# A change to a kernel

A Trainium2 kernel in raw Bass for eight cores. Each change is traced through the code before it is run; then its result is given, and at the end why.

## The inputs

From the reference program:

~~~python
kernel_name = 'mk_seq_preln_d1_jaxref_2048_0dc755'
~~~

The reference program's inputs, by name, type and shape, before any split over the cores:

~~~text
L0_attn_x: float32 [2, 4096, 2048]
L0_attn_wq: float32 [2048, 2048]
L0_attn_wk: float32 [2048, 512]
L0_attn_wv: float32 [2048, 512]
L0_attn_wo: float32 [2048, 2048]
L0_ffn_w_gate: float32 [8192, 2048]
L0_ffn_w_up: float32 [8192, 2048]
L0_ffn_w_down: float32 [2048, 8192]
~~~

## The kernel

This version passes the check below. Parts that the changes do not touch are left out, as marked.

~~~python
import numpy as np
from contextlib import ExitStack
import concourse.bass as bass
import concourse.mybir as mybir
from concourse.bass_utils import run_bass_kernel_spmd
from concourse.alu_op_type import AluOpType as OP
F32 = mybir.dt.float32
BF16 = mybir.dt.bfloat16
F16 = mybir.dt.float16
I32 = mybir.dt.int32
AF = mybir.ActivationFunctionType
AX = mybir.AxisListType.X
B, T, DM = 2, 4096, 2048
H, KVH, HD = 16, 4, 128
NCORE = 4
NTOK = T // NCORE
FI = 8192
SCALE = float(1.0 / np.sqrt(np.float32(HD)))
NEG = -1.0e30
EPS = 1e-5
JOBS = ([("K", 0), ("V", 0), ("K", 1), ("V", 1)]
        + [("Q", hb, t) for hb in range(4) for t in range(2)]
        + [(kv, t) for t in range(2, 8) for kv in ("K", "V")])
NJ = len(JOBS)
# ... lines 25 to 30 left out
    def sums(n):
        nonlocal n_abs
        n = min(n, 128 - n_abs)
        n_abs += n
        return [("A", n_abs - n + i) for i in range(n)]
# ... lines 36 to 40 left out
        elif j in (2, 3, 4, 6, 8):
            it = sums(8)
        elif j in (5, 7, 9):
# ... lines 44 to 52 left out
SIZES = (8, 1, 7, 2, 6, 3, 5, 4)
SIZES_B = (5, 4, 6, 3, 7, 2, 8, 1)
UNITS = [(g, nb - 1) for g in range(4) for nb in (SIZES if g % 2 == 0 else SIZES_B)]
NU = len(UNITS)
RING = 40
S_END = [sum(4 * (i + 1) for _, i in UNITS[:n + 1]) for n in range(NU)]
LEAD = 6
def s_begin(n):
    return S_END[n - 1] if n else 0
def exp_pieces(nb):
    return [(0, nb)] if nb <= 4 else [(0, (nb + 1) // 2), ((nb + 1) // 2, nb)]
X_END = [sum(4 * len(exp_pieces(i + 1)) for _, i in UNITS[:n + 1]) for n in range(NU)]
def x_begin(n):
    return X_END[n - 1] if n else 0
# ... lines 67 to 73 left out
        last = S_END[min(n + 1, NU - 1)]
# ... lines 75 to 81 left out
ORDER = list(attention_order())
N_STEP = 4 * sum(i + 1 for _, i in UNITS)
LAG = 2
def build_nc():
    nc = bass.Bass("TRN2", target_bir_lowering=False)
    ctx = ExitStack()
    def din(name, shape, dt=F32):
        return nc.dram_tensor(name, shape, dt, kind="ExternalInput").ap()
    def dtmp(name, shape, dt=F32):
        return nc.dram_tensor(name, shape, dt, kind="Internal").ap()
# ... lines 92 to 97 left out
    d_wg = din("wg", [64 * 128, 2048])
    d_wu = din("wu", [64 * 128, 2048])
# ... lines 100 to 103 left out
    d_out = nc.dram_tensor("out", [NTOK, DM], F32, kind="ExternalOutput").ap()
# ... lines 105 to 109 left out
    d_o = dtmp("o_sp", [8 * 128, 4096], BF16)
    d_x1 = dtmp("x1_sp", [NTOK, DM])
    d_xs = dtmp("xs_sp", [8, 128])
    d_h = dtmp("h_sp", [64 * 128, NTOK])
    d_rq = dtmp("rq_sp", [8, 128])
    TE, VE, SE, SY, GP = nc.tensor, nc.vector, nc.scalar, nc.sync, nc.gpsimd
    def sem(name):
        return ctx.enter_context(nc.semaphore(name))
    def sems(name, n):
        return [sem(f"{name}{i}") for i in range(n)]
    def sb(c, name, cols, dt):
        return c.enter_context(nc.sbuf_tensor(name, [128, cols], dt))
    def ps(c, name, cols, dt):
        return c.enter_context(nc.psum_tensor(name, [128, cols], dt))
    bar_s = sem("bar")
    bars = [0]
    def bar():
        bars[0] += 1
        for eng in (TE, VE, SE, GP, SY):
            eng.drain().then_inc(bar_s, 1)
        for eng in (TE, VE, SE, GP, SY):
            eng.wait_ge(bar_s, 5 * bars[0])
    cst_in, eps_set = sem("cst_in"), sem("eps_set")
    raw_in = sems("raw_in", 4)
    r_done, x_ctr, x_hi, x_lo = sem("r_done"), sem("x_ctr"), sem("x_hi"), sem("x_lo")
    w_hi, w_lo, wq_mm = sem("w_hi"), sem("w_lo"), sem("wq_mm")
    abs_done = sem("abs_done")
    st_var, st_std, st_set, st_out, mean_in, rstd_in = sem("st_var"), sem("st_std"), sem("st_set"), sem("st_out"), sem("mean_in"), sem("rstd_in")
    job_mm, ev_f, ev_hi, ev_lo = sem("job_mm"), sem("ev_f"), sem("ev_hi"), sem("ev_lo")
    ev_st = sems("ev_st", 2)
    k_in, v_in, q_in = sems("k_in", 2), sems("v_in", 2), sems("q_in", 4)
    ab_in = sems("ab_in", 2)
    a_s, a_ev, a_bias, a_exp, a_t = sem("a_s"), sem("a_ev"), sem("a_bias"), sem("a_exp"), sem("a_t")
    a_h, a_l, a_pv = sem("a_h"), sem("a_l"), sem("a_pv")
    a_den, den_out, den_in = sem("a_den"), sem("den_out"), sems("den_in", 2)
    o_f, o_hi, o_lo, o_st = sem("o_f"), sem("o_hi"), sem("o_lo"), sems("o_st", 2)
    ot_in, wo_in, wo_hi, wo_lo = sems("ot_in", 2), sems("wo_in", 4), sem("wo_hi"), sem("wo_lo")
    xr_in, op_mm, op_ev, x1_st = sems("xr_in", 2), sem("op_mm"), sem("op_ev"), sems("x1_st", 2)
    xn_set, xq_set, xq_h, xq_t, xq_ev, xs_st = (sem("xn_set"), sem("xq_set"), sem("xq_h"), sem("xq_t"),
                                                sem("xq_ev"), sem("xs_st"))
    sc_in, sc_mm, sc_set, xs_in = sem("sc_in"), sem("sc_mm"), sem("sc_set"), sem("xs_in")
    o_var, o_std = sem("o_var"), sem("o_std")
    fw_in, fw_r, fw_q = sems("fw_in", 4), sem("fw_r"), sem("fw_q")
    g_mm, u_mm, g_sc, g_si, h_set, h_max = (sem("g_mm"), sem("u_mm"), sem("g_sc"), sem("g_si"),
                                            sem("h_set"), sem("h_max"))
    h_abs = sem("h_abs")
    h_st = sems("h_st", 3)
    m_tr, m_set, rq_st, rq_in = sem("m_tr"), sem("m_set"), sem("rq_st"), sem("rq_in")
    hr_in, hq_r, hq_set = sems("hr_in", 4), sem("hq_r"), sem("hq_set")
    dw_in, dw_r, dw_q, dw_mm = sems("dw_in", 3), sem("dw_r"), sem("dw_q"), sem("dw_mm")
    d_mm, d_ev = sem("d_mm"), sem("d_ev")
    xd_in, out_st = sems("xd_in", 4), sems("out_st", 4)
    wacc = sb(ctx, "wacc", 192, F32)
    ones = sb(ctx, "ones", 128, F32)
    id16 = sb(ctx, "id16_s", 128, F16)
    id32 = sb(ctx, "id32_s", 128, F32)
    wsc = sb(ctx, "wsc", 16, F32)
    xsc = sb(ctx, "xsc", 8, F32)
    dsc = sb(ctx, "dsc", 16, F32)
    epst = sb(ctx, "epst", 1, F32)
    SY.dma_start(out=id32[:, :], in_=d_id32).then_inc(cst_in, 16)
    SY.dma_start(out=id16[:, :], in_=d_id16).then_inc(cst_in, 16)
    VE.memset(ones[:, :], 1.0)
    VE.memset(epst[:, :], EPS).then_inc(eps_set, 1)
    SE.wait_ge(eps_set, 1)
    abs_src = [d[r * 128:(r + 1) * 128, :] for d in (d_wg, d_wu, d_wd) for r in range(64)]
    pctx = ExitStack()
    wkh = sb(pctx, "wkh", 16 * 512, BF16)
    wkl = sb(pctx, "wkl", 16 * 512, BF16)
    wvh = sb(pctx, "wvh", 16 * 512, BF16)
    wvl = sb(pctx, "wvl", 16 * 512, BF16)
    wqh = sb(pctx, "wqh", 16 * 512, BF16)
    wql = sb(pctx, "wql", 16 * 512, BF16)
    xh = sb(pctx, "xh", 2 * 16 * 512, BF16)
    xl = sb(pctx, "xl", 2 * 16 * 512, BF16)
    raw = sb(pctx, "raw", 4 * 2048, F32)
    mbc = sb(pctx, "mbc", 512, F32)
    rbc = sb(pctx, "rbc", 2 * 512, F32)
    evf = sb(pctx, "evf", 512, F32)
    evb = sb(pctx, "evb", 2 * 1024, BF16)
    bn6 = sb(pctx, "bn6", 96, F32)
    stat = sb(pctx, "stat", 64, F32)
    pj = [ps(pctx, f"pj{i}", 512, F32) for i in range(8)]
    ITEMS = job_items()
    WB = [(d_wk, 0, wkh, wkl), (d_wv, 0, wvh, wvl)] + [(d_wq, 4 * hb, wqh, wql) for hb in range(4)]
    nth = {}
# ... lines 196 to 205 left out
    def rslot(it):
        n = ring_no[it]
        return raw[:, (n % 4) * 2048:(n % 4 + 1) * 2048]
    def raw_count(it):
        return 16 * (ring_no[it] // 4 + 1)
    def xcols(t, q):
        c = (t % 2) * 8192 + q * 2048
        return slice(c, c + 2048)
    def last_job(t):
        return max(j for j, job in enumerate(JOBS) if job[-1] == t)
    def p_steps():
        for li, lst in enumerate(ITEMS):
            j = li - 2
            ev = [("E", j, e) for e in range(4)] if j >= 0 else []
            for it in lst:
                yield it
                if ev:
                    yield ev.pop(0)
            for it in ev:
                yield it
        for e in range(4):
            yield ("E", NJ - 1, e)
    def p_sync():
        for it in p_steps():
            if it[0] == "S":
                t = it[1]
                SY.wait_ge(st_set, t + 1)
                for v in range(2):
                    SY.dma_start(out=d_st[2 * t + v, :].rearrange("(s p) -> p s", p=128),
                                 in_=stat[:, 8 * t:8 * t + 8].rearrange("p (s v) -> p v s", v=2)[:, v, :],
                                 allow_slow_non_contiguous=True).then_inc(st_out, 16)
                SY.wait_ge(st_out, 32 * (t + 1))
                if t:
# ... lines 239 to 248 left out
            if it[0] == "E":
# ... lines 250 to 255 left out
                if job[0] == "K":
                    SY.dma_start(out=d_k[e * 128:(e + 1) * 128, :].rearrange("p (l c) -> p l c", l=2)[
                        :, :, t * 512:(t + 1) * 512],
                        in_=src.rearrange("p (l c) -> p l c", l=2)).then_inc(ev_st[n % 2], 16)
                elif job[0] == "Q":
                    for l in range(2):
# ... lines 262 to 266 left out
                else:
                    r0 = t * 512 + e * 128
                    SY.dma_start(out=d_v.rearrange("(g r) c -> r g c", g=4)[r0:r0 + 128],
                                 in_=src.rearrange("p (g c) -> p g c", g=4)).then_inc(ev_st[n % 2], 16)
                continue
            n = ring_no[it]
# ... lines 273 to 291 left out
            else:
                src = abs_src[it[1]]
            SY.dma_start(out=rslot(it), in_=src).then_inc(raw_in[n % 4], 16)
    def variances(t):
        return stat[:, 8 * t:8 * t + 8].rearrange("p (s v) -> p v s", v=2)[:, 1, :]
    def ev_waits(j, n):
        total = 0
        for r in range(n % 2, n, 2):
            total += 32 if JOBS[r // 4][0] == "Q" else 16
        return total
    def p_dve():
        for it in p_steps():
            if it[0] == "R":
# ... lines 305 to 307 left out
                for c in range(4):
                    last = VE.bn_stats(bn6[:, 24 * s + 6 * c:24 * s + 6 * (c + 1)], sl[:, 512 * c:512 * (c + 1)])
                last.then_inc(r_done, 1)
                if s == 3:
                    VE.drain()
                    for i in range(4):
                        last = VE.bn_aggr(stat[:, 8 * t + 2 * i:8 * t + 2 * i + 2], bn6[:, 24 * i:24 * (i + 1)])
                    last.then_inc(st_var, 1)
            elif it[0] == "S":
                VE.wait_ge(st_std, it[1] + 1)
                VE.reciprocal(variances(it[1]), variances(it[1])).then_inc(st_set, 1)
            elif it[0] == "X":
# ... lines 320 to 323 left out
                VE.tensor_tensor(sl, sl, mbc[:, :].unsqueeze(1).broadcast_to([128, 4, 512]),
                                 op=OP.subtract).then_inc(x_ctr, 1)
            elif it[0] == "W":
                i, q = it[1:]
                hi, lo = WB[i][2:]
                VE.wait_ge(w_hi, nth[it] + 1)
                VE.tensor_tensor(lo[:, q * 2048:(q + 1) * 2048], rslot(it), hi[:, q * 2048:(q + 1) * 2048],
                                 op=OP.subtract).then_inc(w_lo, 1)
            elif it[0] == "E":
                j, e = it[1:]
# ... lines 334 to 341 left out
                if job[0] == "V":
                    VE.wait_ge(st_set, t + 1)
                    VE.tensor_scalar(dst, bank[:, :], stat[:, 8 * t + 2 * e + 1:8 * t + 2 * e + 2], None,
                                     op0=OP.mult).then_inc(ev_f, 1)
                    continue
                VE.wait_ge(rstd_in, 16 * (t + 1))
                rb = rbc[:, (t % 2) * 512:(t % 2 + 1) * 512]
                if job[0] == "K":
                    VE.tensor_tensor(dst, bank[:, :], rb, op=OP.mult).then_inc(ev_f, 1)
                else:
                    VE.scalar_tensor_tensor(dst, bank[:, :], SCALE, rb, op0=OP.mult, op1=OP.mult).then_inc(ev_f, 1)
    def halves(j, n):
        full = evb[:, (n % 2) * 1024:(n % 2 + 1) * 1024]
        if JOBS[j][0] == "V":
            v = full.rearrange("p (g l c) -> p l g c", g=4, l=2)
            return v[:, 0], v[:, 1]
        return full[:, 0:512], full[:, 512:1024]
    def evf_view(j, n):
        f = evf[:, :]
        return f.rearrange("p (g c) -> p g c", g=4) if JOBS[j][0] == "V" else f
    def p_act():
        for it in p_steps():
# ... lines 364 to 366 left out
            elif it[0] == "X":
                t, q = it[1:]
                SE.wait_ge(x_ctr, nth[it] + 1)
                if t >= 2 and q == 0:
                    SE.wait_ge(job_mm, 4 * (last_job(t - 2) + 1))
                SE.copy(xh[:, xcols(t, q)], rslot(it)).then_inc(x_hi, 1)
            elif it[0] == "W":
                i, q = it[1:]
# ... lines 375 to 378 left out
                elif i >= 3:
                    SE.wait_ge(job_mm, 4 * (JOBS.index(("Q", i - 3, 1)) + 1))
                SE.copy(hi[:, q * 2048:(q + 1) * 2048], rslot(it)).then_inc(w_hi, 1)
            elif it[0] == "A":
                SE.wait_ge(raw_in[ring_no[it] % 4], raw_count(it))
                SE.activation(rslot(it), rslot(it), AF.Abs, accum_out=wacc[:, it[1]:it[1] + 1]).then_inc(abs_done, 1)
            elif it[0] == "E":
                j, e = it[1:]
                n = 4 * j + e
                SE.wait_ge(ev_f, n + 1)
                if n >= 2:
                    SE.wait_ge(ev_st[n % 2], ev_waits(j, n))
                SE.copy(halves(j, n)[0], evf_view(j, n)).then_inc(ev_hi, 1)
    def p_pool():
        for it in p_steps():
            if it[0] == "X":
                t, q = it[1:]
                GP.wait_ge(x_hi, nth[it] + 1)
                GP.tensor_tensor(xl[:, xcols(t, q)], rslot(it), xh[:, xcols(t, q)], op=OP.subtract).then_inc(x_lo, 1)
            elif it[0] == "E":
                j, e = it[1:]
                n = 4 * j + e
                GP.wait_ge(ev_hi, n + 1)
                hi, lo = halves(j, n)
                GP.tensor_tensor(lo, evf_view(j, n), hi, op=OP.subtract).then_inc(ev_lo, 1)
    def p_pe():
        for j, job in enumerate(JOBS):
# ... lines 406 to 409 left out
            for k in range(16):
# ... lines 411 to 415 left out
                for e in range(4):
# ... lines 417 to 431 left out
                    if k == 15:
                        last.then_inc(job_mm, 1)
                    elif k % 4 == 3 and e == 3 and job[0] == "Q" and t == 1:
                        last.then_inc(wq_mm, 1)
    VE.wait_ge(cst_in, 32)
    TE.wait_ge(cst_in, 32)
# ... lines 438 to 464 left out
    def s_cols(n, h, b0, b1):
        nb = UNITS[n][1] + 1
        base = 0 if n % 2 == 0 else RING - 4 * nb
        return slice((base + h * nb + b0) * 512, (base + h * nb + b1) * 512)
    def t_end(n):
        return 4 * sum(i + 1 for _, i in UNITS[:n + 1])
    def q_load(n):
        g, i = UNITS[n]
        if n >= 4:
            SY.wait_ge(a_s, S_END[n - 4])
        SY.dma_start(out=qt[:, (n % 4) * 1024:(n % 4 + 1) * 1024],
                     in_=d_q[(g * 8 + i) * 128:(g * 8 + i + 1) * 128, :]).then_inc(q_in[n % 4], 16)
    def kv_load(g):
        if g >= 2:
            SY.wait_ge(a_s, S_END[8 * (g - 1) - 1])
        SY.dma_start(out=kt[:, (g % 2) * 8192:(g % 2 + 1) * 8192],
                     in_=d_k[g * 128:(g + 1) * 128, :]).then_inc(k_in[g % 2], 16)
        if g >= 2:
            SY.wait_ge(a_pv, t_end(8 * (g - 1) - 1))
        for c in range(4):
            r0 = g * T + c * 1024
            SY.dma_start(out=vt[c * 32:(c + 1) * 32, (g % 2) * 8192:(g % 2 + 1) * 8192].rearrange(
                "p (m c) -> p m c", m=32),
                in_=d_v[r0:r0 + 1024, :].rearrange("(m w) c -> w m c", w=32)).then_inc(v_in[g % 2], 16)
    def a_sync():
        SY.dma_start(out=mask[:, :], in_=d_mask).then_inc(cst_in, 16)
# ... lines 491 to 495 left out
        for n in range(NU):
            g = UNITS[n][0]
            SY.wait_ge(a_den, n + 1)
            SY.dma_start(out=d_rd[n, :].rearrange("(h p) -> p h", p=128),
                         in_=rden[:, (n % 2) * 8 + 4:(n % 2) * 8 + 8],
                         allow_slow_non_contiguous=True).then_inc(den_out, 16)
            SY.wait_ge(den_out, 16 * (n + 1))
            if n >= 2:
# ... lines 504 to 515 left out
    def o_store(n):
        g, i = UNITS[n]
        SY.wait_ge(o_lo, n + 1)
        SY.dma_start(out=d_o[i * 128:(i + 1) * 128, :].rearrange("p (l c) -> p l c", l=2)[
            :, :, g * 512:(g + 1) * 512],
            in_=ob[:, (n % 2) * 1024:(n % 2 + 1) * 1024].rearrange("p (l c) -> p l c", l=2)
        ).then_inc(o_st[n % 2], 16)
    def trim(n, b, c):
        return 32 * c if b == UNITS[n][1] else 0
    def a_pe():
        def scores(s, n, h, b):
# ... lines 527 to 540 left out
            TE.matmul(out, qh, kl, start=False, stop=False)
            TE.matmul(out, ql, kh, start=False, stop=True).then_inc(a_s, 1)
        def turn(m, n, b, c):
            g, i = UNITS[n]
            if b == 0 and c == 0:
                TE.wait_ge(a_exp, X_END[n])
            if m >= 3:
                TE.wait_ge(a_l, m - 2)
            for h in range(4):
                src = sring[:, s_cols(n, h, b, b + 1)][:, 128 * c:128 * (c + 1)]
                last = TE.transpose(t_ps[m % 3][:, h * 128:(h + 1) * 128], src, id32[:, :])
            last.then_inc(a_t, 1)
        def values(m, n, b, c):
            g, i = UNITS[n]
# ... lines 555 to 568 left out
            TE.matmul(out, vh, pl, start=False, stop=False)
            TE.matmul(out, vl, ph, start=False, stop=end).then_inc(a_pv, 1)
        TE.wait_ge(cst_in, 48)
        done = []
# ... lines 573 to 582 left out
    def a_dve():
        def take(s, n, h, b):
# ... lines 585 to 590 left out
            if b == i:
                VE.tensor_tensor(dst, s_ps[s % 3][:, :], mask[:, :], op=OP.add).then_inc(a_ev, 1)
                VE.wait_ge(a_ev, s + 1)
                VE.tensor_scalar(dst, dst, 1.0, NEG, op0=OP.mult, op1=OP.max, accum_out=cmx[:, mc:mc + 1])
                VE.drain()
                m0 = mc - i
                VE.tensor_reduce(nbias[:, (n % 2) * 4 + h:(n % 2) * 4 + h + 1], cmx[:, m0:m0 + i + 1], axis=AX,
                                 op=OP.max, negate=True).then_inc(a_bias, 1)
            else:
                VE.tensor_scalar(dst, s_ps[s % 3][:, :], 1.0, NEG, op0=OP.mult, op1=OP.max,
                                 accum_out=cmx[:, mc:mc + 1]).then_inc(a_ev, 1)
        def low(m, n, b, c):
            r = trim(n, b, c)
            pc = (m % 4) * 1024
            VE.wait_ge(a_h, m + 1)
            VE.tensor_tensor(ptb[:, pc + 512:pc + 1024].rearrange("p (h q) -> p h q", h=4)[:, :, r:],
                             t_ps[m % 3][:, :].rearrange("p (h q) -> p h q", h=4)[:, :, r:],
                             ptb[:, pc:pc + 512].rearrange("p (h q) -> p h q", h=4)[:, :, r:],
                             op=OP.subtract).then_inc(a_l, 1)
        def sums(n):
            g, i = UNITS[n]
# ... lines 612 to 622 left out
        def out_scale(n):
            VE.wait_ge(a_pv, t_end(n))
            VE.wait_ge(den_in[n % 2], 16 * (n // 2 + 1))
            if n >= 2:
                VE.wait_ge(o_lo, n - 1)
            VE.tensor_tensor(of[:, (n % 2) * 512:(n % 2 + 1) * 512], o_ps[n % 2][:, :],
                             dbc[:, (n % 2) * 512:(n % 2 + 1) * 512], op=OP.mult).then_inc(o_f, 1)
        VE.wait_ge(cst_in, 48)
        done = []
# ... lines 632 to 645 left out
    def a_act():
        n_ab = [0]
        def high(m, n, b, c):
            r = trim(n, b, c)
            pc = (m % 4) * 1024
            SE.wait_ge(a_t, m + 1)
            if m >= 4:
                SE.wait_ge(a_pv, m - 3)
            SE.copy(ptb[:, pc:pc + 512].rearrange("p (h q) -> p h q", h=4)[:, :, r:],
                    t_ps[m % 3][:, :].rearrange("p (h q) -> p h q", h=4)[:, :, r:]).then_inc(a_h, 1)
        def expo(n, h, piece):
            g, i = UNITS[n]
            b0, b1 = exp_pieces(i + 1)[piece]
            SE.wait_ge(a_bias, 4 * n + h + 1)
            if n >= 2 and h == 0 and piece == 0:
                SE.wait_ge(a_den, n - 1)
            dc = (n % 2) * 8 + 4 * piece + h
            row = sring[:, s_cols(n, h, b0, b1)]
            SE.activation(row, row, AF.Exp, bias=nbias[:, (n % 2) * 4 + h:(n % 2) * 4 + h + 1], scale=1.0,
                          accum_out=den[:, dc:dc + 1]).then_inc(a_exp, 1)
        def out_high(n):
            SE.wait_ge(o_f, n + 1)
            if n >= 2:
                SE.wait_ge(o_st[n % 2], 16 * (n // 2))
            SE.copy(ob[:, (n % 2) * 1024:(n % 2) * 1024 + 512], of[:, (n % 2) * 512:(n % 2 + 1) * 512]).then_inc(o_hi, 1)
        def abs_load(a):
            if a >= 2:
                SE.wait_ge(abs_done, 128 + a - 1)
            SE.dma_start(out=abw[:, (a % 2) * 2048:(a % 2 + 1) * 2048], in_=abs_src[128 + a]).then_inc(ab_in[a % 2], 16)
        def abs_sum():
            a = n_ab[0]
            n_ab[0] += 1
            sl = abw[:, (a % 2) * 2048:(a % 2 + 1) * 2048]
            SE.wait_ge(ab_in[a % 2], 16 * (a // 2 + 1))
            SE.activation(sl, sl, AF.Abs, accum_out=wacc[:, 128 + a:129 + a]).then_inc(abs_done, 1)
            if a >= 1 and a + 1 < 64:
                abs_load(a + 1)
# ... lines 683 to 709 left out
    def a_pool():
        for n in range(NU):
            GP.wait_ge(o_hi, n + 1)
            GP.tensor_tensor(ob[:, (n % 2) * 1024 + 512:(n % 2 + 1) * 1024], of[:, (n % 2) * 512:(n % 2 + 1) * 512],
                             ob[:, (n % 2) * 1024:(n % 2) * 1024 + 512], op=OP.subtract).then_inc(o_lo, 1)
    a_sync()
    a_pe()
# ... lines 717 to 722 left out
    xq = sb(xctx, "xq", 16 * NTOK, F16)
# ... lines 724 to 734 left out
    def o_sync():
        def rows(i):
            if i >= 2:
                SY.wait_ge(xn_set, i - 1)
                SY.wait_ge(x1_st[i % 2], 16 * (i // 2))
            SY.dma_start(out=x1[:, (i % 2) * 2048:(i % 2 + 1) * 2048],
                         in_=d_xr[i * 128:(i + 1) * 128, :]).then_inc(xr_in[i % 2], 16)
        def turned(i):
            if i >= 2:
                SY.wait_ge(op_mm, 4 * (i - 1))
            SY.dma_start(out=ot[:, (i % 2) * 4096:(i % 2 + 1) * 4096],
                         in_=d_o[i * 128:(i + 1) * 128, :]).then_inc(ot_in[i % 2], 16)
# ... lines 747 to 756 left out
        for i in range(8):
# ... lines 758 to 763 left out
            SY.dma_start(out=d_xs[i, :].unsqueeze(1), in_=xsc[:, i:i + 1],
                         allow_slow_non_contiguous=True).then_inc(xs_st, 16)
            if i + 2 < 8:
                rows(i + 2)
# ... lines 768 to 770 left out
    def o_act():
        for k in range(16):
            SE.wait_ge(wo_in[k % 4], 16 * (k // 4 + 1))
            SE.copy(woh[:, k * 2048:(k + 1) * 2048], wraw[:, (k % 4) * 2048:(k % 4 + 1) * 2048]).then_inc(wo_hi, 1)
        for i in range(8):
            SE.wait_ge(o_var, i + 1)
            SE.activation(sto[:, 2:3], sto[:, 1:2], AF.Sqrt, bias=epst[:, 0:1]).then_inc(o_std, 1)
            SE.wait_ge(xq_set, i + 1)
            if i:
                SE.wait_ge(xq_t, 2 * i)
            SE.copy(xh16[:, :], xn[:, :].bitcast(I32)).then_inc(xq_h, 1)
            for half in range(2):
                SE.wait_ge(xq_t, 2 * i + half + 1)
                SE.copy(xq[:, :].rearrange("p (k t) -> p k t", k=16)[:, 8 * half:8 * half + 8, i * 128:(i + 1) * 128],
                        oj[4 * (i % 2) + half][:, :].bitcast(F16).rearrange("p (k t) -> p k t", k=8)
                        ).then_inc(xq_ev, 1)
    def o_dve():
        for k in range(16):
            VE.wait_ge(wo_hi, k + 1)
            VE.tensor_tensor(wol[:, k * 2048:(k + 1) * 2048], wraw[:, (k % 4) * 2048:(k % 4 + 1) * 2048],
                             woh[:, k * 2048:(k + 1) * 2048], op=OP.subtract).then_inc(wo_lo, 1)
        for i in range(8):
            row = x1[:, (i % 2) * 2048:(i % 2 + 1) * 2048]
            VE.wait_ge(xr_in[i % 2], 16 * (i // 2 + 1))
            for e in range(4):
                VE.wait_ge(op_mm, 4 * i + e + 1)
                c = slice(e * 512, (e + 1) * 512)
                VE.tensor_tensor(row[:, c], oj[4 * (i % 2) + e][:, :], row[:, c], op=OP.add).then_inc(op_ev, 1)
            VE.drain()
            for c in range(4):
# ... lines 801 to 806 left out
            if i:
                VE.wait_ge(xq_h, i)
            VE.tensor_scalar(xn[:, :], row, sto[:, 0:1], sto[:, 2:3], op0=OP.subtract, op1=OP.mult).then_inc(xn_set, 1)
            VE.drain()
            VE.tensor_reduce(sto[:, 3:4], xn[:, :], axis=AX, op=OP.max, apply_absolute_value=True)
# ... lines 812 to 815 left out
            VE.drain()
            VE.tensor_scalar(xn[:, :].bitcast(I32), xn[:, :], sto[:, 4:5], None, op0=OP.mult).then_inc(xq_set, 1)
    def o_pe():
        def turn(i):
            TE.wait_ge(xq_h, i + 1)
            for half in range(2):
                bank = oj[4 * (i % 2) + half][:, :].bitcast(F16)
                TE.wait_ge(op_ev, 4 * i + half + 1)
                for k in range(8):
                    last = TE.transpose(bank[:, k * 128:(k + 1) * 128],
                                        xh16[:, (8 * half + k) * 128:(8 * half + k + 1) * 128], id16[:, :])
                last.then_inc(xq_t, 1)
        for i in range(8):
            TE.wait_ge(ot_in[i % 2], 16 * (i // 2 + 1))
            for k in range(16):
                if i == 0:
                    TE.wait_ge(wo_lo, k + 1)
                if k == 13 and i:
                    turn(i - 1)
                oc = (i % 2) * 4096 + k * 128
                oh, ol = ot[:, oc:oc + 128], ot[:, oc + 2048:oc + 2176]
                for e in range(4):
                    bank = oj[4 * (i % 2) + e]
                    if k == 0 and i >= 2:
                        TE.wait_ge(op_ev, 4 * (i - 2) + e + 1)
                        if e < 2:
                            TE.wait_ge(xq_ev, 2 * (i - 2) + e + 1)
                    c = slice(k * 2048 + e * 512, k * 2048 + (e + 1) * 512)
                    TE.matmul(bank[:, :], oh, woh[:, c], start=(k == 0), stop=False)
                    TE.matmul(bank[:, :], oh, wol[:, c], start=False, stop=False)
                    last = TE.matmul(bank[:, :], ol, woh[:, c], start=False, stop=(k == 15))
                    if k == 15:
                        last.then_inc(op_mm, 1)
        turn(7)
    o_sync()
    o_act()
    o_dve()
    o_pe()
    bar()
    octx.close()
    sctx = ExitStack()
    scp = ps(sctx, "scp", 4, F32)
    def scale_dve():
        VE.wait_ge(abs_done, 192)
        VE.tensor_reduce(wsc[:, 12:15], wacc[:, :].rearrange("p (w i) -> p w i", w=3), axis=AX, op=OP.add
                         ).then_inc(sc_in, 1)
        VE.wait_ge(sc_mm, 1)
        VE.tensor_scalar(wsc[:, 0:3], scp[:, 0:3], float(2.0 ** -24), EPS, op0=OP.mult, op1=OP.add)
        VE.drain()
        VE.reciprocal(wsc[:, 4:7], wsc[:, 0:3]).then_inc(sc_set, 1)
    def scale_pe():
        TE.wait_ge(sc_in, 1)
        TE.matmul(scp[:, 0:3], ones[:, :], wsc[:, 12:15], start=True, stop=True).then_inc(sc_mm, 1)
    scale_dve()
    scale_pe()
    bar()
    sctx.close()
    gctx = ExitStack()
    fraw = sb(gctx, "fraw", 4 * 2048, F32)
    fq = sb(gctx, "fq", 4 * 2048, F16)
    xsb = sb(gctx, "xsb", NTOK, F32)
    gsc = sb(gctx, "gsc", 2 * NTOK, F32)
    hb = sb(gctx, "hb", 3 * NTOK, F32)
    hab = sb(gctx, "hab", 2 * NTOK, F32)
    rmax = sb(gctx, "rmax", NTOK, F32)
    gps = [ps(gctx, f"gps{i}", NTOK, F32) for i in range(2)]
    ups = [ps(gctx, f"ups{i}", NTOK, F32) for i in range(2)]
    def fslot(n):
        return fraw[:, (n % 4) * 2048:(n % 4 + 1) * 2048]
    def g_sync():
        def load(n):
            if n >= 4:
                SY.wait_ge(fw_q, n - 3)
            src = (d_wg, d_wu)[n % 2]
            SY.dma_start(out=fslot(n), in_=src[(n // 2) * 128:(n // 2 + 1) * 128, :]).then_inc(fw_in[n % 4], 16)
        SY.dma_start(out=xsb[:, :], in_=d_xs.rearrange("i p -> (i p)").partition_broadcast(128)).then_inc(xs_in, 16)
        for n in range(4):
            load(n)
        for f in range(64):
            if f < 62:
                load(2 * f + 4)
                load(2 * f + 5)
            SY.wait_ge(h_set, f + 1)
            SY.dma_start(out=d_h[f * 128:(f + 1) * 128, :], in_=hb[:, (f % 3) * NTOK:(f % 3 + 1) * NTOK]
                         ).then_inc(h_st[f % 3], 16)
    def g_dve():
        def scaled(n):
            VE.wait_ge(fw_in[n % 4], 16 * (n // 4 + 1))
            VE.tensor_scalar(fslot(n).bitcast(I32), fslot(n), wsc[:, 4 + n % 2:5 + n % 2], None, op0=OP.mult)
        def clipped(n):
            if n >= 4:
                VE.wait_ge(g_mm if n % 2 == 0 else u_mm, n // 2 - 1)
            VE.tensor_scalar(fq[:, (n % 4) * 2048:(n % 4 + 1) * 2048], fslot(n).bitcast(I32), -1.0, 1.0,
                             op0=OP.max, op1=OP.min).then_inc(fw_q, 1)
        def largest(f):
            VE.wait_ge(h_abs, f + 1)
            if f >= 1:
                VE.wait_ge(h_max, f)
            VE.tensor_tensor(rmax[:, :], hab[:, (f % 2) * NTOK:(f % 2 + 1) * NTOK], rmax[:, :], op=OP.max
                             ).then_inc(h_max, 1)
        VE.wait_ge(xs_in, 16)
        VE.tensor_scalar(xsb[:, :], xsb[:, :], wsc[:, 0:1], None, op0=OP.mult)
        VE.memset(rmax[:, :], 0.0)
        scaled(0)
        scaled(1)
        VE.drain()
        clipped(0)
        clipped(1)
        for f in range(64):
            more = f < 63
            if more:
                scaled(2 * f + 2)
                scaled(2 * f + 3)
                VE.drain()
                clipped(2 * f + 2)
            gs = gsc[:, (f % 2) * NTOK:(f % 2 + 1) * NTOK]
            h = hb[:, (f % 3) * NTOK:(f % 3 + 1) * NTOK]
            VE.wait_ge(g_mm, f + 1)
            VE.tensor_tensor(gs, gps[f % 2][:, :], xsb[:, :], op=OP.mult).then_inc(g_sc, 1)
            if more:
                clipped(2 * f + 3)
            VE.wait_ge(u_mm, f + 1)
            VE.wait_ge(g_si, f + 1)
            if f >= 3:
                VE.wait_ge(h_st[f % 3], 16 * (f // 3))
                VE.wait_ge(h_abs, f - 2)
            VE.tensor_tensor(h, ups[f % 2][:, :], gs, op=OP.mult).then_inc(h_set, 1)
            if f >= 1:
                largest(f - 1)
        largest(63)
    def g_act():
        for f in range(64):
            gs = gsc[:, (f % 2) * NTOK:(f % 2 + 1) * NTOK]
            SE.wait_ge(g_sc, f + 1)
            SE.activation(gs, gs, AF.Silu).then_inc(g_si, 1)
            SE.wait_ge(h_set, f + 1)
            if f >= 2:
                SE.wait_ge(h_max, f - 1)
            SE.activation(hab[:, (f % 2) * NTOK:(f % 2 + 1) * NTOK], hb[:, (f % 3) * NTOK:(f % 3 + 1) * NTOK],
                          AF.Abs).then_inc(h_abs, 1)
    def g_pe():
        for f in range(64):
            for w, bank, done, free in ((0, gps[f % 2], g_mm, g_sc), (1, ups[f % 2], u_mm, h_set)):
                n = 2 * f + w
                TE.wait_ge(fw_q, n + 1)
                if f >= 2:
                    TE.wait_ge(free, f - 1)
                for half in range(2):
                    c = slice(half * 512, (half + 1) * 512)
                    for k in range(16):
                        last = TE.matmul(bank[:, c], fq[:, (n % 4) * 2048 + k * 128:(n % 4) * 2048 + (k + 1) * 128],
                                         xq[:, k * NTOK + half * 512:k * NTOK + (half + 1) * 512],
                                         start=(k == 0), stop=(k == 15))
                last.then_inc(done, 1)
    g_sync()
    g_dve()
    g_act()
    g_pe()
    def m_pe():
        TE.wait_ge(h_max, 64)
        TE.wait_ge(g_sc, 63)
        for i in range(8):
            last = TE.transpose(gps[0][:, i * 128:(i + 1) * 128], rmax[:, i * 128:(i + 1) * 128], id32[:, :])
        last.then_inc(m_tr, 1)
    def m_dve():
        VE.wait_ge(m_tr, 1)
        VE.tensor_reduce(dsc[:, 0:8], gps[0][:, :].rearrange("p (i f) -> p i f", i=8), axis=AX, op=OP.max)
        VE.drain()
        VE.tensor_scalar(xsc[:, :], xsc[:, :], wsc[:, 1:2], None, op0=OP.mult)
        VE.drain()
        VE.tensor_tensor(dsc[:, 0:8], dsc[:, 0:8], xsc[:, :], op=OP.mult)
        VE.drain()
        VE.tensor_scalar(dsc[:, 0:8], dsc[:, 0:8], float(1.0 / 127.0), EPS, op0=OP.mult, op1=OP.add)
        VE.drain()
        VE.tensor_scalar(dsc[:, 8:16], dsc[:, 0:8], wsc[:, 2:3], None, op0=OP.mult)
        VE.reciprocal(dsc[:, 0:8], dsc[:, 0:8])
        VE.drain()
        VE.tensor_tensor(xsc[:, :], xsc[:, :], dsc[:, 0:8], op=OP.mult).then_inc(m_set, 1)
    def m_sync():
        SY.wait_ge(m_set, 1)
        SY.dma_start(out=d_rq.rearrange("i p -> p i"), in_=xsc[:, :],
                     allow_slow_non_contiguous=True).then_inc(rq_st, 16)
        SY.wait_ge(rq_st, 16)
        for s in range(3):
            SY.wait_ge(h_st[s], 16 * len(range(s, 64, 3)))
    m_pe()
    m_dve()
    m_sync()
    bar()
    gctx.close()
    xctx.close()
    dctx = ExitStack()
    hq = sb(dctx, "hq", 64 * NTOK, F16)
    hraw = sb(dctx, "hraw", 4 * NTOK, F32)
    rqb = sb(dctx, "rqb", NTOK, F32)
    draw = sb(dctx, "draw", 3 * 2048, F32)
    dq = sb(dctx, "dq", 3 * 2048, F16)
    xd = sb(dctx, "xd", 4 * 512, F32)
    dps = [ps(dctx, f"dps{i}", 512, F32) for i in range(8)]
    def d_sync():
        def h_load(f):
            if f >= 4:
                SY.wait_ge(hq_set, f - 3)
            SY.dma_start(out=hraw[:, (f % 4) * NTOK:(f % 4 + 1) * NTOK], in_=d_h[f * 128:(f + 1) * 128, :]
                         ).then_inc(hr_in[f % 4], 16)
        def x_load(r):
            p, i = divmod(r, 8)
            if r >= 4:
                SY.wait_ge(out_st[r % 4], 16 * (r // 4))
            SY.dma_start(out=xd[:, (r % 4) * 512:(r % 4 + 1) * 512],
                         in_=d_x1[i * 128:(i + 1) * 128, p * 512:(p + 1) * 512]).then_inc(xd_in[r % 4], 16)
        def x_store(r):
            p, i = divmod(r, 8)
            SY.wait_ge(d_ev, r + 1)
            SY.dma_start(out=d_out[i * 128:(i + 1) * 128, p * 512:(p + 1) * 512],
                         in_=xd[:, (r % 4) * 512:(r % 4 + 1) * 512]).then_inc(out_st[r % 4], 16)
        SY.dma_start(out=rqb[:, :], in_=d_rq.rearrange("i p -> (i p)").partition_broadcast(128)).then_inc(rq_in, 16)
        for n in range(64):
            if n >= 3:
                SY.wait_ge(dw_q, n - 2)
            SY.dma_start(out=draw[:, (n % 3) * 2048:(n % 3 + 1) * 2048], in_=d_wd[n * 128:(n + 1) * 128, :]
                         ).then_inc(dw_in[n % 3], 16)
            if n < 16:
                for f in range(4 * n, 4 * n + 4):
                    h_load(f)
            if n == 8:
                for r in range(4):
                    x_load(r)
            if n % 16 == 3 and n > 16:
                for r in range(8 * (n // 16 - 1), 8 * (n // 16)):
                    x_store(r)
# ... lines 1047 to 1053 left out
    def d_dve():
        def weights(n):
# ... lines 1056 to 1058 left out
            if n < 16:
                for f in range(4 * n, 4 * n + 4):
                    sl = hraw[:, (f % 4) * NTOK:(f % 4 + 1) * NTOK]
                    VE.wait_ge(hr_in[f % 4], 16 * (f // 4 + 1))
                    VE.tensor_tensor(sl.bitcast(I32), sl, rqb[:, :], op=OP.mult).then_inc(hq_r, 1)
            VE.drain()
            if n >= 3:
# ... lines 1066 to 1070 left out
            VE.tensor_scalar(dq[:, (n % 3) * 2048:(n % 3 + 1) * 2048], raw_n.bitcast(I32), -1.0, 1.0,
                             op0=OP.max, op1=OP.min).then_inc(dw_q, 1)
        def take(r):
            p, i = divmod(r, 8)
            sl = xd[:, (r % 4) * 512:(r % 4 + 1) * 512]
            VE.wait_ge(d_mm, r + 1)
            VE.wait_ge(xd_in[r % 4], 16 * (r // 4 + 1))
            VE.scalar_tensor_tensor(sl, dps[i][:, :], dsc[:, 8 + i:9 + i], sl, op0=OP.mult, op1=OP.add
                                    ).then_inc(d_ev, 1)
# ... lines 1080 to 1087 left out
    def d_act():
        for f in range(64):
            SE.wait_ge(hq_r, f + 1)
            SE.copy(hq[:, f * NTOK:(f + 1) * NTOK], hraw[:, (f % 4) * NTOK:(f % 4 + 1) * NTOK].bitcast(I32)
                    ).then_inc(hq_set, 1)
    def d_pe():
        for n in range(64):
# ... lines 1095 to 1098 left out
            for i in range(8):
# ... lines 1100 to 1106 left out
                if it == 15:
                    last.then_inc(d_mm, 1)
            if it < 15:
                last.then_inc(dw_mm, 1)
    d_sync()
    d_dve()
# ... lines 1113 to 1122 left out
    def quarters(w):
        return np.ascontiguousarray(w.reshape(4, 4, 128, 512).transpose(0, 2, 1, 3)).reshape(4 * 128, 2048)
    def columns(w):
        return np.ascontiguousarray(w.reshape(64, 128, 16, 128).transpose(0, 3, 2, 1)).reshape(64 * 128, 2048)
# ... lines 1127 to 1135 left out
    for core in range(8):
# ... lines 1137 to 1148 left out
def assemble_out(results):
    out = np.empty((B, NTOK, NCORE, DM), dtype=np.float32)
    for core in range(8):
        b, j = divmod(core, NCORE)
        out[b, :, j] = results[core]["out"]
    return out.reshape(B, T, DM)
def kernel(**inputs):
    in_maps = make_in_maps(**inputs)
    nc = build_nc()
    res = run_bass_kernel_spmd(nc, in_maps, core_ids=list(range(8)))
    return assemble_out(res.results)
~~~

## The check

Each version is built for the chip and then run in the instruction-level simulator with its race detector on. The run must end, and the outputs must be finite and agree with the reference within bounds. A version can fail by a data race, a semaphore race, a deadlock, NaN or inf, wrong values, a read of memory that it has not written, or a refusal by the build. The simulator fills memory that was never written with NaN and refuses most reads of bytes that still belong to an earlier tile. The race detector takes semaphore waits and drains, with what follows from them, as order. Queue order serves between TensorE's matmuls and transposes, except in the row-tile case below; on another engine it does not order a compute instruction's write after an earlier compute instruction's read, whatever the distance. It also counts as data races, when nothing orders them, two engines on one PSUM bank and 32-partition quadrant, reads included; two matmuls from different row tiles of one tiling mode into one bank and quadrant; and two Pool instructions in which different Q7 cores both read or both write the same 16 partitions, the cores being counted from each operand's start partition. A wait on an engine's compute instruction covers its earlier compute instructions. Most reads of SBUF or PSUM bytes last written under another tensor's name are refused, padding included.

## Change 1, to the kernel above

~~~diff
--- before.py
+++ after.py
@@ -150,10 +150,11 @@
     sc_in, sc_mm, sc_set, xs_in = sem("sc_in"), sem("sc_mm"), sem("sc_set"), sem("xs_in")
     o_var, o_std = sem("o_var"), sem("o_std")
     fw_in, fw_r, fw_q = sems("fw_in", 4), sem("fw_r"), sem("fw_q")
-    g_mm, u_mm, g_sc, g_si, h_set, h_max = (sem("g_mm"), sem("u_mm"), sem("g_sc"), sem("g_si"),
-                                            sem("h_set"), sem("h_max"))
+    g_sc, g_si, h_set, h_max, t_set, s_set = (sem("g_sc"), sem("g_si"), sem("h_set"), sem("h_max"),
+                                              sem("t_set"), sem("s_set"))
+    p_mm, p_cp, p_q, p_ev = sem("p_mm"), sem("p_cp"), sem("p_q"), sem("p_ev")
     h_abs = sem("h_abs")
-    h_st = sems("h_st", 3)
+    h_st = sems("h_st", 2)
     m_tr, m_set, rq_st, rq_in = sem("m_tr"), sem("m_set"), sem("rq_st"), sem("rq_in")
     hr_in, hq_r, hq_set = sems("hr_in", 4), sem("hq_r"), sem("hq_set")
     dw_in, dw_r, dw_q, dw_mm = sems("dw_in", 3), sem("dw_r"), sem("dw_q"), sem("dw_mm")
@@ -871,115 +872,214 @@
     bar()
     sctx.close()
     gctx = ExitStack()
-    fraw = sb(gctx, "fraw", 4 * 2048, F32)
-    fq = sb(gctx, "fq", 4 * 2048, F16)
+    fraw = sb(gctx, "fraw", 3 * 2048, F32)
+    fq = sb(gctx, "fq", 3 * 4096, F16)
+    fs = sb(gctx, "fs", 3 * 4096, F16)
+    xc = sb(gctx, "xc", 4 * 4096, F16)
     xsb = sb(gctx, "xsb", NTOK, F32)
     gsc = sb(gctx, "gsc", 2 * NTOK, F32)
-    hb = sb(gctx, "hb", 3 * NTOK, F32)
+    hb = sb(gctx, "hb", 2 * 2 * NTOK, F32)
     hab = sb(gctx, "hab", 2 * NTOK, F32)
     rmax = sb(gctx, "rmax", NTOK, F32)
-    gps = [ps(gctx, f"gps{i}", NTOK, F32) for i in range(2)]
-    ups = [ps(gctx, f"ups{i}", NTOK, F32) for i in range(2)]
+    pcp = sb(gctx, "pcp", 2 * 4 * 512, F32)
+    gp = [ps(gctx, f"gp{i}", 512, F32) for i in range(8)]
+    NP = 32
+    xv = xq[:, :].rearrange("p (l k c) -> p l k c", l=2, k=8)
+    B11, B12, B21, B22 = xv[:, 0, :, 0:512], xv[:, 0, :, 512:1024], xv[:, 1, :, 0:512], xv[:, 1, :, 512:1024]
+    T1, T2, T3, T4 = (xc[:, 4096 * i:4096 * (i + 1)].rearrange("p (k c) -> p k c", k=8) for i in range(4))
     def fslot(n):
-        return fraw[:, (n % 4) * 2048:(n % 4 + 1) * 2048]
+        return fraw[:, (n % 3) * 2048:(n % 3 + 1) * 2048]
+    def quad(t, r, l):
+        c = (t % 3) * 4096 + r * 2048 + l * 1024
+        return fq[:, c:c + 1024]
+    def comb(t, i):
+        c = (t % 3) * 4096 + i * 1024
+        return fs[:, c:c + 1024]
+    def copied(t, i):
+        c = ((t % 2) * 4 + i) * 512
+        return pcp[:, c:c + 512]
+    def result(t):
+        if t % 2 == 0:
+            return gsc[:, :]
+        return hb[:, (t // 2 % 2) * 2 * NTOK:(t // 2 % 2 + 1) * 2 * NTOK]
     def g_sync():
         def load(n):
-            if n >= 4:
-                SY.wait_ge(fw_q, n - 3)
-            src = (d_wg, d_wu)[n % 2]
-            SY.dma_start(out=fslot(n), in_=src[(n // 2) * 128:(n // 2 + 1) * 128, :]).then_inc(fw_in[n % 4], 16)
+            if n >= 3:
+                SY.wait_ge(fw_q, n - 2)
+            p, r = divmod(n, 4)
+            f = 2 * p + r % 2
+            src = (d_wg, d_wu)[r // 2]
+            SY.dma_start(out=fslot(n), in_=src[f * 128:(f + 1) * 128, :]).then_inc(fw_in[n % 3], 16)
         SY.dma_start(out=xsb[:, :], in_=d_xs.rearrange("i p -> (i p)").partition_broadcast(128)).then_inc(xs_in, 16)
-        for n in range(4):
+        for n in range(3):
             load(n)
-        for f in range(64):
-            if f < 62:
-                load(2 * f + 4)
-                load(2 * f + 5)
-            SY.wait_ge(h_set, f + 1)
-            SY.dma_start(out=d_h[f * 128:(f + 1) * 128, :], in_=hb[:, (f % 3) * NTOK:(f % 3 + 1) * NTOK]
-                         ).then_inc(h_st[f % 3], 16)
+        for p in range(NP):
+            for n in range(4 * p + 6 if p else 3, min(4 * p + 10, 4 * NP)):
+                load(n)
+            SY.wait_ge(h_set, p + 1)
+            SY.dma_start(out=d_h[p * 256:(p + 1) * 256, :].rearrange("(r p) c -> p r c", p=128),
+                         in_=result(2 * p + 1).rearrange("p (r c) -> p r c", r=2)).then_inc(h_st[p % 2], 16)
     def g_dve():
         def scaled(n):
-            VE.wait_ge(fw_in[n % 4], 16 * (n // 4 + 1))
-            VE.tensor_scalar(fslot(n).bitcast(I32), fslot(n), wsc[:, 4 + n % 2:5 + n % 2], None, op0=OP.mult)
-        def clipped(n):
-            if n >= 4:
-                VE.wait_ge(g_mm if n % 2 == 0 else u_mm, n // 2 - 1)
-            VE.tensor_scalar(fq[:, (n % 4) * 2048:(n % 4 + 1) * 2048], fslot(n).bitcast(I32), -1.0, 1.0,
-                             op0=OP.max, op1=OP.min).then_inc(fw_q, 1)
-        def largest(f):
-            VE.wait_ge(h_abs, f + 1)
-            if f >= 1:
-                VE.wait_ge(h_max, f)
-            VE.tensor_tensor(rmax[:, :], hab[:, (f % 2) * NTOK:(f % 2 + 1) * NTOK], rmax[:, :], op=OP.max
-                             ).then_inc(h_max, 1)
+            w = n // 2 % 2
+            VE.wait_ge(fw_in[n % 3], 16 * (n // 3 + 1))
+            VE.tensor_scalar(fslot(n).bitcast(I32), fslot(n), wsc[:, 4 + w:5 + w], None, op0=OP.mult).then_inc(fw_r, 1)
+        def finish(t):
+            p = t // 2
+            VE.wait_ge(p_ev, t + 1)
+            if t % 2 == 0:
+                gv = gsc[:, :].rearrange("p (r c) -> p r c", r=2)
+                VE.tensor_tensor(gv, gv, xsb[:, :].unsqueeze(1).broadcast_to([128, 2, NTOK]), op=OP.mult
+                                 ).then_inc(g_sc, 1)
+            else:
+                VE.wait_ge(g_si, p + 1)
+                h = result(t)
+                VE.tensor_tensor(h, h, gsc[:, :], op=OP.mult).then_inc(h_set, 1)
+        def largest(p):
+            VE.wait_ge(h_abs, p + 1)
+            for r in range(2):
+                if r or p:
+                    VE.wait_ge(h_max, 2 * p + r)
+                VE.tensor_tensor(rmax[:, :], hab[:, r * NTOK:(r + 1) * NTOK], rmax[:, :], op=OP.max).then_inc(h_max, 1)
         VE.wait_ge(xs_in, 16)
         VE.tensor_scalar(xsb[:, :], xsb[:, :], wsc[:, 0:1], None, op0=OP.mult)
         VE.memset(rmax[:, :], 0.0)
         scaled(0)
         scaled(1)
-        VE.drain()
-        clipped(0)
-        clipped(1)
-        for f in range(64):
-            more = f < 63
+        VE.tensor_tensor(T1, B12, B11, op=OP.subtract).then_inc(t_set, 1)
+        VE.tensor_tensor(T3, B22, B12, op=OP.subtract).then_inc(t_set, 1)
+        VE.wait_ge(t_set, 1)
+        VE.tensor_tensor(T2, B22, T1, op=OP.subtract).then_inc(t_set, 1)
+        VE.wait_ge(t_set, 3)
+        VE.tensor_tensor(T4, B21, T2, op=OP.subtract).then_inc(t_set, 1)
+        scaled(2)
+        scaled(3)
+        for t in range(2 * NP):
+            bank = gp[4 * (t % 2):4 * (t % 2) + 4]
+            d = result(t)
+            if t:
+                finish(t - 1)
+            if t >= 3 and t % 2:
+                largest((t - 3) // 2)
+            VE.wait_ge(p_mm, 7 * t + 3)
+            VE.wait_ge(p_cp, 3 * t + 2)
+            VE.tensor_tensor(copied(t, 2), bank[3][:, :], copied(t, 1), op=OP.add).then_inc(p_q, 1)
+            if t + 2 < 2 * NP:
+                scaled(2 * t + 4)
+            if t % 2 == 0 and t:
+                VE.wait_ge(h_set, t // 2)
+            elif t >= 4:
+                VE.wait_ge(h_st[t // 2 % 2], 16 * (t // 4))
+                VE.wait_ge(h_abs, t // 2 - 1)
+            VE.wait_ge(p_mm, 7 * t + 4)
+            VE.tensor_tensor(d[:, 0:512], bank[1][:, :], copied(t, 0), op=OP.add)
+            if t + 2 < 2 * NP:
+                scaled(2 * t + 5)
+            VE.wait_ge(p_cp, 3 * t + 3)
+            VE.wait_ge(p_q, t + 1)
+            VE.tensor_tensor(d[:, 1536:2048], copied(t, 3), copied(t, 2), op=OP.add)
+            VE.wait_ge(p_mm, 7 * t + 6)
+            VE.tensor_tensor(d[:, 512:1024], bank[2][:, :], copied(t, 3), op=OP.add)
+            VE.wait_ge(p_mm, 7 * t + 7)
+            VE.tensor_tensor(d[:, 1024:1536], bank[3][:, :], copied(t, 3), op=OP.add).then_inc(p_ev, 1)
+        finish(2 * NP - 1)
+        largest(NP - 1)
+    def g_act():
+        def ternary(n):
+            t = n // 2
+            SE.wait_ge(fw_r, n + 1)
+            if t >= 3:
+                SE.wait_ge(p_mm, 7 * (t - 3) + 7)
+                SE.wait_ge(s_set, 4 * (t - 3) + 4)
+            c = (t % 3) * 4096 + (n % 2) * 2048
+            SE.activation(fq[:, c:c + 2048], fslot(n).bitcast(I32), AF.Sign).then_inc(fw_q, 1)
+        def copy(t, i, b, done):
+            SE.wait_ge(p_mm, 7 * t + done)
+            SE.copy(copied(t, i), gp[4 * (t % 2) + b][:, :]).then_inc(p_cp, 1)
+        def absolute(p):
+            SE.wait_ge(h_set, p + 1)
+            if p:
+                SE.wait_ge(h_max, 2 * p)
+            SE.activation(hab[:, :], result(2 * p + 1), AF.Abs).then_inc(h_abs, 1)
+        for n in range(4):
+            ternary(n)
+        for t in range(2 * NP):
+            more = t + 2 < 2 * NP
+            if t >= 2:
+                SE.wait_ge(p_ev, t - 1)
+            copy(t, 0, 0, 1)
+            copy(t, 1, 2, 2)
+            if t % 2:
+                SE.wait_ge(g_sc, t // 2 + 1)
+                SE.activation(gsc[:, :], gsc[:, :], AF.Silu).then_inc(g_si, 1)
+            elif t:
+                absolute(t // 2 - 1)
             if more:
-                scaled(2 * f + 2)
-                scaled(2 * f + 3)
-                VE.drain()
-                clipped(2 * f + 2)
-            gs = gsc[:, (f % 2) * NTOK:(f % 2 + 1) * NTOK]
-            h = hb[:, (f % 3) * NTOK:(f % 3 + 1) * NTOK]
-            VE.wait_ge(g_mm, f + 1)
-            VE.tensor_tensor(gs, gps[f % 2][:, :], xsb[:, :], op=OP.mult).then_inc(g_sc, 1)
+                ternary(2 * t + 4)
+            copy(t, 3, 0, 5)
             if more:
-                clipped(2 * f + 3)
-            VE.wait_ge(u_mm, f + 1)
-            VE.wait_ge(g_si, f + 1)
-            if f >= 3:
-                VE.wait_ge(h_st[f % 3], 16 * (f // 3))
-                VE.wait_ge(h_abs, f - 2)
-            VE.tensor_tensor(h, ups[f % 2][:, :], gs, op=OP.mult).then_inc(h_set, 1)
-            if f >= 1:
-                largest(f - 1)
-        largest(63)
-    def g_act():
-        for f in range(64):
-            gs = gsc[:, (f % 2) * NTOK:(f % 2 + 1) * NTOK]
-            SE.wait_ge(g_sc, f + 1)
-            SE.activation(gs, gs, AF.Silu).then_inc(g_si, 1)
-            SE.wait_ge(h_set, f + 1)
-            if f >= 2:
-                SE.wait_ge(h_max, f - 1)
-            SE.activation(hab[:, (f % 2) * NTOK:(f % 2 + 1) * NTOK], hb[:, (f % 3) * NTOK:(f % 3 + 1) * NTOK],
-                          AF.Abs).then_inc(h_abs, 1)
+                ternary(2 * t + 5)
+        absolute(NP - 1)
+    def g_pool():
+        for t in range(2 * NP):
+            GP.wait_ge(fw_q, 2 * t + 2)
+            if t >= 3:
+                GP.wait_ge(p_mm, 7 * (t - 3) + 7)
+            GP.tensor_tensor(comb(t, 0), quad(t, 1, 0), quad(t, 1, 1), op=OP.add).then_inc(s_set, 1)
+            GP.tensor_tensor(comb(t, 2), quad(t, 0, 0), quad(t, 1, 0), op=OP.subtract).then_inc(s_set, 1)
+            GP.wait_ge(s_set, 4 * t + 1)
+            GP.tensor_tensor(comb(t, 1), comb(t, 0), quad(t, 0, 0), op=OP.subtract).then_inc(s_set, 1)
+            GP.wait_ge(s_set, 4 * t + 3)
+            GP.tensor_tensor(comb(t, 3), quad(t, 0, 1), comb(t, 1), op=OP.subtract).then_inc(s_set, 1)
     def g_pe():
-        for f in range(64):
-            for w, bank, done, free in ((0, gps[f % 2], g_mm, g_sc), (1, ups[f % 2], u_mm, h_set)):
-                n = 2 * f + w
-                TE.wait_ge(fw_q, n + 1)
-                if f >= 2:
-                    TE.wait_ge(free, f - 1)
-                for half in range(2):
-                    c = slice(half * 512, (half + 1) * 512)
-                    for k in range(16):
-                        last = TE.matmul(bank[:, c], fq[:, (n % 4) * 2048 + k * 128:(n % 4) * 2048 + (k + 1) * 128],
-                                         xq[:, k * NTOK + half * 512:k * NTOK + (half + 1) * 512],
-                                         start=(k == 0), stop=(k == 15))
-                last.then_inc(done, 1)
+        def product(t, w, b, bank, start):
+            for k in range(8):
+                last = TE.matmul(bank[:, :], w[:, k * 128:(k + 1) * 128], b[:, k, :], start=(start and k == 0),
+                                 stop=(k == 7), skip_group_check=True)
+            last.then_inc(p_mm, 1)
+        for t in range(2 * NP):
+            bank = gp[4 * (t % 2):4 * (t % 2) + 4]
+            if t >= 2:
+                TE.wait_ge(p_ev, t - 1)
+            TE.wait_ge(fw_q, 2 * t + 1)
+            product(t, quad(t, 0, 0), B11, bank[0], True)
+            TE.wait_ge(s_set, 4 * t + 1)
+            if t == 0:
+                TE.wait_ge(t_set, 1)
+            product(t, comb(t, 0), T1, bank[2], True)
+            TE.wait_ge(s_set, 4 * t + 2)
+            if t == 0:
+                TE.wait_ge(t_set, 2)
+            product(t, comb(t, 2), T3, bank[3], True)
+            product(t, quad(t, 0, 1), B21, bank[1], True)
+            TE.wait_ge(s_set, 4 * t + 3)
+            TE.wait_ge(p_cp, 3 * t + 1)
+            if t == 0:
+                TE.wait_ge(t_set, 3)
+            product(t, comb(t, 1), T2, bank[0], False)
+            TE.wait_ge(s_set, 4 * t + 4)
+            TE.wait_ge(p_cp, 3 * t + 2)
+            product(t, comb(t, 3), B22, bank[2], False)
+            TE.wait_ge(fw_q, 2 * t + 2)
+            TE.wait_ge(p_q, t + 1)
+            if t == 0:
+                TE.wait_ge(t_set, 4)
+            product(t, quad(t, 1, 1), T4, bank[3], False)
     g_sync()
     g_dve()
     g_act()
+    g_pool()
     g_pe()
     def m_pe():
         TE.wait_ge(h_max, 64)
-        TE.wait_ge(g_sc, 63)
+        TE.wait_ge(p_ev, 64)
         for i in range(8):
-            last = TE.transpose(gps[0][:, i * 128:(i + 1) * 128], rmax[:, i * 128:(i + 1) * 128], id32[:, :])
+            last = TE.transpose(gp[i // 4][:, i % 4 * 128:(i % 4 + 1) * 128], rmax[:, i * 128:(i + 1) * 128], id32[:, :])
         last.then_inc(m_tr, 1)
     def m_dve():
         VE.wait_ge(m_tr, 1)
-        VE.tensor_reduce(dsc[:, 0:8], gps[0][:, :].rearrange("p (i f) -> p i f", i=8), axis=AX, op=OP.max)
+        for b in range(2):
+            VE.tensor_reduce(dsc[:, 4 * b:4 * b + 4], gp[b][:, :].rearrange("p (i f) -> p i f", i=4), axis=AX, op=OP.max)
         VE.drain()
         VE.tensor_scalar(xsc[:, :], xsc[:, :], wsc[:, 1:2], None, op0=OP.mult)
         VE.drain()
@@ -996,8 +1096,8 @@
         SY.dma_start(out=d_rq.rearrange("i p -> p i"), in_=xsc[:, :],
                      allow_slow_non_contiguous=True).then_inc(rq_st, 16)
         SY.wait_ge(rq_st, 16)
-        for s in range(3):
-            SY.wait_ge(h_st[s], 16 * len(range(s, 64, 3)))
+        for s in range(2):
+            SY.wait_ge(h_st[s], 16 * (NP // 2))
     m_pe()
     m_dve()
     m_sync()
~~~

### Trace

1. Hunks in order.
 - Semaphores: `g_mm`, `u_mm` go; `t_set`, `s_set`, `p_mm`, `p_cp`, `p_q`, `p_ev` come; `h_st` has two.
 - Buffers: `fraw` 3 slots, `fq` and `fs` 3 x 4096 F16, `xc` 4 x 4096 F16, `hb` 4096, `pcp` 4096 F32; PSUM `gp0..7`, 512 columns each.
 - `g_sync`, `g_dve`, `g_act`, `g_pe` rewritten, `g_pool` added: seven products per step t, 64 steps.
 - `m_pe`, `m_dve` use `gp[0]`, `gp[1]`; `m_sync` waits on two `h_st`.

2. Space, KiB per partition: `fraw` 24, `fq` 24, `fs` 24, `xc` 32, `xsb` 4, `gsc` 8, `hb` 16, `hab` 8, `rmax` 4, `pcp` 16, sum 160, plus the visible `xq` 32 = 192. The later down phase holds `hq` 128, `hraw` 16, `rqb` 4, `draw` 24, `dq` 12, `xd` 8 = 192 and builds. The permanent tensors, 2212 bytes, are common to both. The new peak equals one that already fits, as far as the printed `xctx` shows. PSUM: eight 2 KiB banks, as before.

3. Algebra. Is the seven-product scheme right? Pool forms S1 = A21+A22, S3 = A11-A21, S2 = S1-A11, S4 = A12-S2. DVE forms T1 = B12-B11, T3 = B22-B12, T2 = B22-T1, T4 = B21-T2.
 - bank0 = A11·B11, copied to slot 0, then += S2·T2 (U2), copied to slot 3.
 - bank2 = S1·T1, copied to slot 1, then += S4·B22. bank3 = S3·T3; slot 2 = bank3 + slot 1; then bank3 += A22·T4. bank1 = A12·B21.
 - C11 = bank1 + slot 0; C12 = bank2 + U2; C21 = bank3 + U2; C22 = U2 + slot 2.
 With T4 = B21-T2, adding is the right sign for C21. All four are correct.

4. Layouts. `xq` was written as `(k t)` with 16 k of 1024; `(l k c)` with l=2, k=8 splits the contraction in half. `quad` takes 1024 columns per half, eight 128-blocks, matching. Row block r is f = 2p + r%2, and `d_h` stores `(r p)` at p*256, so f lands at f*128. `w = n // 2 % 2` picks gate for even t and up for odd, the same rule as `r // 2` in `load`.

5. Rounding. Integers up to 127 give T4 at most 508 and S4 at most 4, exact in F16; sums of 1024 terms stay far below 2^24. Does `AF.Sign` replace the clip? The scaled value is already int32, so sign equals clamp to ±1, with 0 staying 0. The Trainium skill lists sign among the 1-ULP functions.

6. Weights ring. `load(n)` waits `fw_q >= n-2`, which is `ternary(n-3)` done. `scaled(n)` waits `fw_in[n%3]` at 16(n//3+1); only one load per slot is in flight. `ternary(n)` waits `fw_r >= n+1`. For t=3 (n=6), it waits `p_mm >= 7` and `s_set >= 4`: PE and Pool have both left slot 0. Closed.

7. Pool. Step t waits `fw_q >= 2t+2` and, at t=3, `p_mm >= 7`. comb1 reads comb0 after `s_set >= 4t+1`; comb3 reads comb1 after `s_set >= 4t+3`. Could comb(3,0) overwrite comb(0,0) while comb1 of t=0 still reads it? Pool had waited `s_set >= 3`, which is that read's completion. comb(3,1) over comb(0,1): `s_set >= 5` at t=1 covers comb3 of t=0. Every operand starts at partition 0, so each Q7 core keeps its own 16 partitions. F16 SBUF operands only, no PSUM.

8. PSUM banks. PE increments: bank0 +1, bank2 +2, bank3 +3, bank1 +4, bank0 +5, bank2 +6, bank3 +7.
 - ACT reads bank0 after 7t+1; PE returns to bank0 after `p_cp >= 3t+1`.
 - ACT reads bank2 after 7t+2; PE returns after `p_cp >= 3t+2`.
 - DVE reads bank3 after 7t+3; PE returns after `p_q >= t+1`.
 - DVE final reads wait 7t+4, 7t+6, 7t+7. ACT's second bank0 read waits 7t+5.
 Reuse at t+2 waits `p_ev >= t+1`, incremented by DVE's last read; DVE had waited `p_cp >= 3t+3`, so ACT's read is also covered. ACT and DVE never share a bank at one time.

9. Accumulation bits. Each bank holds one chain; `start=True` at k=0 only, and the second product uses `start=False`. By the Trainium skill's PSUM page, the bits set by the first product make the second add. No other chain clears the same bank in between. `skip_group_check=True` concerns the group check.

10. `pcp`. ACT writes slot t%2 after `p_ev >= t-1`, so DVE's reads of t-2 are over. DVE's own write of copied(t,2) over the slot it read at t-2: `finish(t-1)` has waited `p_ev >= t` first, which covers it. The read of copied(t,2) follows `p_q >= t+1`.

11. `gsc` and `hb`. Even t=2: DVE runs `finish(1)` (waits `g_si >= 1`), then `h_set >= 1` before writing `gsc`, so Silu and the product are done. Odd t=5: p=2 goes to `hb` slot 0, waits `h_st[0] >= 16` (store 0) and `h_abs >= 1`. t=63: p=31, slot 1, `h_st[1] >= 240`, fifteen stores 1,3..29. In-place `finish` reads follow `p_ev >= t+1`.

12. `hab`, `rmax`. `absolute(p)` waits `h_set >= p+1` and `h_max >= 2p`; `largest(p)` waits `h_abs >= p+1` and `h_max >= 2p+r`. The first has only the `rmax` memset behind it, and `p_ev` waits cover that. `largest` runs at t=3..63 odd (0..30) and once at the end: 64 increments, as `m_pe` wants.

13. T tiles. T2 waits `t_set >= 1`, T4 waits 3; T3 is the second increment. PE at t=0 waits 1, 2, 3, 4 for T1, T3, T2, T4. Ordered.

14. Deadlock? Start: ACT does n=0..3; load(3) needs `fw_q >= 1`, given by ternary(0). At step t: PE's first three products need ternaries 2t and 2t+1, done two steps earlier. ACT copies 0 and 1, so DVE makes slot 2 and runs `scaled(2t+4)`, whose load needs `fw_q >= 2t+2`. Then ACT's `ternary(2t+4)` proceeds, then copy 3. At odd t, ACT's wait `g_sc >= t//2+1` comes from `finish(t-1)`, ahead of the work DVE does in trip t. At even t=2, `absolute(0)` waits on `h_set >= 1` from `finish(1)` at the head of that DVE trip; `largest(0)` at t=3 follows.

15. SY's order: p=0 loads 3..9 and then waits `h_set >= 1`, met at the head of DVE trip 2; load 10 is first needed at trip 3. p=1 loads 10..13; load 13 needs `fw_q >= 11`, ternary(10), trip 3; load 14 is needed at trip 5 after `h_set >= 2` at trip 4. Store 0 is issued well before trip 5 wants it. Last: p=30 starts at 126 and loads through 127; p=31 loads none. No cycle.

16. Tail. `m_pe` waits `h_max >= 64` and `p_ev >= 64`, so both engines have left `gp[0..1]`; four 128-column fp32 transposes fit each bank. The two reduces fill `dsc` 0:4 and 4:8. `m_sync` waits 256 on each `h_st`, 16 stores each. The `bar()` follows.

17. Weighing. No fault found. The riskiest new access is PE adding S2·T2 into bank0 while ACT copies the same bank; `TE.wait_ge(p_cp, 3 * t + 1)` closes it. Residual doubt lies in acceptance of `skip_group_check` and Sign on int32 input. The forecast is a pass.

Verdict before the run: it passes the check (chance of passing: 87 in 100).

### Result

The version passed the check. It also gave the right result on a Trainium2 chip.

## Why change 1 passed

A near version failed with a data race:

~~~text
RaceCondition: Single-core race (core 0)
READ(rmax) without proper synchronization with prior op WRITE(rmax) which is DVE instruction #2530, but this READ is only synchronized with DVE instructions through #2528.
Prior Instruction I-24956 : DVE TensorTensor out=[dt.float32@rmax_set:[[1024, 128], [1, 1024]]] in=[dt.float32@hab_set:[[2048, 128], [1, 1024]], dt.float32@rmax_set:[[1024, 128], [1, 1024]]] op=AluOpType.max  update:S[h_max]++1
Current Instruction I-24958 : DVE TensorTensor out=[dt.float32@rmax_set:[[1024, 128], [1, 1024]]] in=[dt.float32@hab_set+1024:[[2048, 128], [1, 1024]], dt.float32@rmax_set:[[1024, 128], [1, 1024]]] op=AluOpType.max  update:S[h_max]++1
~~~

From that version to this one:

~~~diff
--- before.py
+++ after.py
@@ -984,5 +984,4 @@
             VE.tensor_tensor(d[:, 1024:1536], bank[3][:, :], copied(t, 3), op=OP.add).then_inc(p_ev, 1)
         finish(2 * NP - 1)
-        largest(NP - 2)
         largest(NP - 1)
     def g_act():
~~~

`rmax` is a running maximum: each `VE.tensor_tensor(rmax[:, :], ...)` in `largest` reads what the previous one on the same engine wrote. The check does not take Vector queue order as enough, and the Trainium skill reports that a Vector read right after a same-engine write, with no semaphore between them, can see stale data. The guard is `VE.wait_ge(h_max, 2 * p + r)`. It is right only while the number of earlier maxima is exactly `2 * p + r`, so each p must run once, in order.

In this version the loop calls `largest((t - 3) // 2)` at odd t from 3 to 63, which is p = 0 to 30, and `largest(NP - 1)` adds p = 31. That makes 64 increments, which `TE.wait_ge(h_max, 64)` matches.

The near version also calls `largest(NP - 2)`, a second p = 30. `h_max` stands at 62 when it begins. Its r = 0 maximum is the 63rd, yet its r = 1 waits only for 61, so nothing orders that read after the 63rd write. The message shows this shape: I-24956 reads the first half of `hab`, I-24958 the half at +1024, and the write at #2530 is covered only through #2528. The message does not name the call, but in every earlier call r = 1 waits for its own r = 0 maximum, and the repeated call is the only line that differs. The early release of `m_pe` at 64 of 66 increments is not run.

The trace in hindsight. The forecast was right. Step 12 decided the point the near run exposes: it quoted `h_max >= 2p+r` and counted 31 calls in the loop plus one at the end, 64 increments. Recounted: 2212 permanent bytes, 192 KiB in both phases, `h_st[1] >= 240` for fifteen stores, 256 per `h_st` at the tail, and T4 at most 508.

Step 17 ranked the bank0 accumulation as riskiest; its closing line holds, but the near run shows the tighter count is in `largest`. The result settles step 17's doubts about `skip_group_check` and Sign on an int32 input. Step 5's bound of 127 on `xq` rests on the left-out lines of `o_dve`.

To carry over. When a running accumulator on the Vector engine is guarded by a semaphore count computed from a loop index, count the calls and check that each index runs exactly once and in order. A repeated index leaves its wait already met, so its read is unordered unless another wait or an explicit drain covers it.
